# A change to a kernel

A Trainium2 kernel in Tile for eight cores. Each change is traced through the code before it is run; then its result is given, and at the end why.

## The inputs

From the reference program:

~~~python
kernel_name = 'mk_conv_preact_d1_conv_nchw128_fff1d3'
_drawn_inputs = setup_float32
def setup_float32(seed: int = 0):
    np.random.seed(seed)
    _w = jnp.asarray
    def _rec_inputs():
        import jax
        import jax.numpy as jnp
        _gk = jax.random.key(0)
        x = -0.0003972 + 0.9999 * jax.random.normal(jax.random.fold_in(_gk, 1), (64, 128, 64, 25), jnp.float32)
        return x
    x = _rec_inputs()
    def _L0_conv_setup():
        import jax, jax.numpy as jnp
        import numpy as np
        N_HEAD = 8
        key = jax.random.key(0)
        ks = jax.random.split(key, 5)
        N, C, T, V = (64, 128, 64, 25)
        x = jax.random.normal(ks[0], (N, C, T, V), dtype=jnp.float32)
        Wa = jax.random.normal(ks[1], (C, C), dtype=jnp.float32) * (1.0 / np.sqrt(C))
        ba = jax.random.normal(ks[2], (C,), dtype=jnp.float32) * 0.01
        Wp = jax.random.normal(ks[3], (C, C), dtype=jnp.float32) * (1.0 / np.sqrt(C))
        bp = jax.random.normal(ks[4], (C,), dtype=jnp.float32) * 0.01
        temp = jnp.ones((N_HEAD, 1), dtype=jnp.float32)
        denom_bias = jnp.zeros((N_HEAD, 1, 1), dtype=jnp.float32)
        return {'x': x, 'Wa': Wa, 'ba': ba, 'Wp': Wp, 'bp': bp, 'temp': temp, 'denom_bias': denom_bias}
    _L0_conv_all = _L0_conv_setup()
    _L0_conv_in = {k: v for k, v in _L0_conv_all.items() if k in ('Wa', 'ba', 'Wp', 'bp', 'temp', 'denom_bias', )}
    del _L0_conv_all
    return {
        "x": x,
        "L0_conv_Wa": _L0_conv_in["Wa"],
        "L0_conv_ba": _L0_conv_in["ba"],
        "L0_conv_Wp": _L0_conv_in["Wp"],
        "L0_conv_bp": _L0_conv_in["bp"],
        "L0_conv_temp": _L0_conv_in["temp"],
        "L0_conv_denom_bias": _L0_conv_in["denom_bias"],
    }
def setup_float32(seed=0):
    import zlib
    import numpy as np
    out = dict(_drawn_inputs(seed))
    spreads = {'L0_conv_temp': (1.0, 0.6), 'L0_conv_denom_bias': (0.0, 2.0)}
    factors = {'L0_conv_Wa': 25.622, 'L0_conv_ba': 200.0, 'L0_conv_Wp': 25.876, 'L0_conv_bp': 8.0}
    for name, (base, spread) in spreads.items():
        noise = np.random.default_rng([zlib.crc32(name.encode()), seed]).standard_normal(out[name].shape)
        drawn = base * np.exp(spread * noise) if base else spread * noise
        out[name] = jnp.asarray(drawn.astype(out[name].dtype))
    for name, factor in factors.items():
        out[name] = (out[name] * factor).astype(out[name].dtype)
    return out
def setup_inputs():
    return {k: jnp.asarray(v).astype(jnp.bfloat16) for k, v in setup_float32(0).items()}
~~~

## The kernel

This version passes the check below. Parts that the changes do not touch are left out, as marked.

~~~python
import numpy as np
import ml_dtypes
from concourse import mybir, bass
from concourse.libnrt import PhysicalAddress, get_dma_mask_from_physical, logical_to_physical_core_id
BF = mybir.dt.bfloat16
F32 = mybir.dt.float32
F16 = mybir.dt.float16
A = mybir.AluOpType
AF = mybir.ActivationFunctionType
AX = mybir.AxisListType.X
EPS_DEN = 1e-8
NB = 13
T = 1600
HALF = [(0, 6), (6, 13)]
LO = [0, 768]
LEN = [768, 832]
RING = 3
PERIOD = 232.9
CHOICE = dict(
    xn='20111000', sqA='22012110', evA='11010010', sqB='00221101', evB='11001000', cr='01000001', sq1='11010101',
    q='10010011', prA='11011000', prB='00000000', pr0='10101111', qT='00010000', cr2='11101110', yA='00001000',
    fA='01001000', gA='00000000', yB='01010000', fB='11110000', gB='00100100')
FIRST = dict(
    bn0=621.5, bn1=930.9, bn2=-96.4, bn3=337.2, f0=-10.9, f1=686.7, f2=-103.4, f3=550.2, f4=-628.1, xn=-22.6,
    WA=-548.5, wA=-244.0, sqA=73.4, TA=454.9, evA=-419.5, WB=-431.9, wB=-28.4, sqB=62.9, TB=84.0, evB=-41.4,
    triA=-249.9, sumA=-130.7, sumB=-177.5, split=-132.4, turn=220.9, cr=-145.3, carA=-21.5, triB=-196.9,
    carB=168.3, lnA=102.2, invA=327.9, mulA=657.0, lnB=5.4, invB=-563.0, mulB=215.3, lgA=393.8, lgB=-131.8,
    sq1=361.5, max0=-347.6, max1=180.6, max2=399.6, max3=22.3, e=-434.6, q=74.7, C=-55.7, d=173.9, lnd=8.1,
    prA=246.9, prB=102.1, pr0=442.3, q2=890.9, qt=400.3, qT=-182.2, triA2=-107.1, sumA2=88.0, sumB2=313.1,
    split2=-255.0, turn2=-147.0, cr2=-24.8, carA2=-263.4, triB2=-60.5, carB2=125.2, ldA=20.7, selA=334.9,
    rA=-461.2, yA=5.1, oA=-308.7, fA=-676.5, gA=-20.0, ldB=-189.3, selB=459.8, rB=-637.2, yB=192.3, oB=84.5,
    fB=396.3, gB=848.5, X=42.3, wait=344.4, N=-286.4, XA=247.3, XB=115.0)
LAG = 0.2
class Plan:
    def __init__(self, pools):
        self.jobs, self.names, self.pools = [], {}, dict(pools)
    def add(self, name, engine, time, after, run, take=None, give=None, at=0.0, rank=0.0):
        kind, s = name.rsplit(".", 1)
        options = engine if isinstance(engine, dict) else {engine: time}
        engine = list(options)[int(CHOICE.get(kind, "0" * 8)[int(s)])]
        job = dict(name=name, kind=kind, engine=engine, time=options[engine], run=run, take=take, options=options,
                   give=give, at=at, rank=rank, after=[self.names[a] for a in after if a in self.names], users=[])
        for a in job["after"]:
            a["users"].append(job)
        self.jobs.append(job)
        self.names[name] = job
    def order(self):
        tail = {}
        for job in reversed(self.jobs):
            tail[job["name"]] = job["time"] + max([tail[u["name"]] + LAG for u in job["users"]], default=0.0)
        key = lambda job: job["rank"] + FIRST.get(job["kind"], -tail[job["name"]])
        free = dict(self.pools)
        engine_free = {}
        left = list(self.jobs)
        done, now, placed, gives = {}, 0.0, [], []
        while left:
            for t, kind in [g for g in gives if g[0] <= now]:
                free[kind] += 1
            gives = [g for g in gives if g[0] > now]
            moved, next_time = False, float("inf")
            for job in sorted(left, key=key):
                if any(a["name"] not in done for a in job["after"]):
                    continue
                engine = job["engine"]
                ready = max([job["at"], engine_free.get(engine, 0.0)] + [
                    done[a["name"]][0] + (LAG if done[a["name"]][1] != engine else 0.06) for a in job["after"]])
                if ready > now + 1e-9:
                    next_time = min(next_time, ready)
                    continue
                if job["take"] and not free[job["take"]]:
                    continue
                if job["take"]:
                    free[job["take"]] -= 1
                end = now + job["time"]
                engine_free[engine] = end
                done[job["name"]] = (end, engine)
                if job["give"]:
                    gives.append((end + LAG, job["give"]))
                placed.append((now, job, engine))
                left.remove(job)
                moved = True
                break
            if not moved:
                next_time = min([next_time] + [g[0] for g in gives])
                assert next_time < float("inf"), [job["name"] for job in left[:9]]
                now = next_time
        return placed
def input_shard_spec():
    return {"x": (("core_a", "core_b", "hbm"), None, None, None)}
def blk_tokens(b):
    return (1472, 1600) if b == 12 else (128 * b, 128 * b + 128)
def const_bf16():
    i = np.arange(128)
    eye = np.eye(128)
    tri = (i[:, None] <= i[None, :]).astype(np.float32)
    late = (i[:, None] >= 64).astype(np.float32)
    head = (i[:, None] // 16 == np.arange(8)[None, :]).astype(np.float32)
    cols = [eye, tri, tri * late, np.ones((128, 128)), np.ones((128, 128)) * late, head]
    return np.concatenate(cols, axis=1).astype(ml_dtypes.bfloat16)
def const_carry():
    cm = np.zeros((128, T), np.float32)
    t = np.arange(T)
    for k in range(12):
        cm[k] = cm[32 + k] = t >= 128 * (k + 1)
    return cm.astype(ml_dtypes.bfloat16)
def const_select():
    m = np.zeros((NB + 1, 8, NB, 8, 16), np.float32)
    for b in range(NB):
        for h in range(8):
            m[b, h, b, h] = -1.0
            m[NB, h, b, h] = 1.0
    return m.reshape(112, NB * 128).astype(np.float16)
def const_f32():
    i = np.arange(128)
    eye = np.eye(128)
    avg = (i[:, None] // 4 == i[None, :] // 4) * 0.25
    return np.concatenate([eye, avg, np.ones((128, 128))], axis=1).astype(np.float32)
def kernel(tc, ins, outs):
    nc = tc.nc
    ctx = nc.allow_low_precision(reason="bf16 operands of fp32 accumulations")
    with ctx:
        _kernel(tc, nc, ins, outs)
def _kernel(tc, nc, ins, outs):
    V, S, G, PE = nc.vector, nc.scalar, nc.gpsimd, nc.tensor
# ... lines 125 to 130 left out
    with tc.sbuf_pool(name="const", bufs=1) as cp, \
# ... lines 132 to 136 left out
        xs = [cp.tile([128, T], BF, name=f"x{s}") for s in range(8)]
        land = [lp.tile([128, 7, T], BF, name=f"land{k}") for k in range(RING)]
        cb = cp.tile([128, 5 * 128 + 8], BF, name="cb")
        cf = cp.tile([128, 384], F32, name="cf")
        cm = cp.tile([128, T], BF, name="cm")
        sel = cp.tile([112, NB, 128], F16, name="sel")
        wa_n = cp.tile([128, 128], BF, name="wa_n")
        wp_n = cp.tile([128, 128], BF, name="wp_n")
        vec = cp.tile([128, 2], BF, name="vec")
        tmpb = cp.tile([128, 8], BF, name="tmpb")
# ... lines 147 to 159 left out
        eye, tri, tri12, ones, ones64 = (cb[:, 128 * k:128 * k + 128] for k in range(5))
        eyef, avgf, onesf = (cf[:, 128 * k:128 * k + 128] for k in range(3))
        waT = cp.tile([128, 128], BF, name="waT")
        wpT = cp.tile([128, 128], BF, name="wpT")
        tb = cp.tile([128, 8], BF, name="tb")
        bias = cp.tile([128, 2], F32, name="bias")
        t0 = smp.tile([128, 1024], BF, name="T", tag="s")
        PE.transpose(t0[:, 0:128], wa_n[:], eye)
        PE.transpose(t0[:, 128:256], wp_n[:], eye)
        V.tensor_copy(out=waT[:], in_=t0[:, 0:128])
        V.tensor_scalar(out=wpT[:], in0=t0[:, 128:256], scalar1=-1.0, scalar2=None, op0=A.mult)
        V.tensor_tensor(out=tb[:], in0=tmpb[:], in1=cb[:, 640:648], op=A.mult)
        V.tensor_copy(out=bias[:, 1:2], in_=vec[:, 1:2])
        s0 = smp.tile([128, 512], F32, name="sm", tag="s")
        PE.matmul(s0[:, 0:1], lhsT=waT[:], rhs=vec[:, 1:2], start=True, stop=True)
        V.tensor_tensor(out=bias[:, 0:1], in0=vec[:, 0:1], in1=s0[:, 0:1], op=A.subtract)
        crs = [cp.tile([128, 128], BF, name=f"cr{k}") for k in range(4)]
        hls = [cp.tile([128, 44], BF, name=f"hl{k}") for k in range(4)]
        for c in crs + hls:
            V.memset(c[:], 0.0)
        eyeh = cp.tile([128, 128], F16, name="eyeh")
        V.tensor_copy(out=eyeh[:], in_=eye)
        def copy(engine, out, in_):
            if engine == "act":
                S.activation(out=out, in_=in_, func=AF.Identity)
            else:
                V.tensor_copy(out=out, in_=in_)
        epsb = cp.tile([128, 1], F32, name="epsb")
        V.memset(epsb[:], 1e-5)
        tinyb = cp.tile([128, 1], F32, name="tinyb")
        V.memset(tinyb[:], 1e-18)
        mvs = cp.tile([128, 8, 2], F32, name="mvs")
        rs = cp.tile([128, 2, 8], F32, name="rs")
        qs = [cp.tile([128, NB + 1, 8], F32, name=f"q{k}") for k in range(3)]
        for q in qs:
            V.memset(q[:, NB], 0.0)
        SL = [slice(LO[h], LO[h] + LEN[h]) for h in range(2)]
        ENG = dict(dve=V, pool=G, act=S)
        plan = Plan(dict(big=3, s=2))
        def add_stats(s):
            t = {}
            for k in range(4):
                def run(engine, k=k):
                    if k == 0:
                        t["st"] = wp.tile([128, 4, 6], F32, name="st", bufs=3)
                    V.bn_stats(out=t["st"][:, k], in_=xs[s][:, 400 * k:400 * k + 400])
                    if k == 3:
                        V.bn_aggr(out=mvs[:, s], in_=t["st"][:])
                plan.add(f"bn{k}.{s}", "dve", 0.485 + 0.1 * (k == 3), [f"bn{k - 1}.{s}"] if k else [], run,
                         at=1.4 + 0.3 * k if s == 0 else 4.0 + 1.25 * s, rank=PERIOD * s)
        def add_norm(a, z):
            n = z - a
            mean, var = mvs[:, a:z, 0], mvs[:, a:z, 1]
            t = {}
            def f0(engine):
                m2 = t["m2"] = wp.tile([128, 6], F32, name="m2")
                V.tensor_tensor(out=m2[:, 0:n], in0=mean, in1=mean, op=A.mult)
                V.tensor_tensor(out=var, in0=var, in1=m2[:, 0:n], op=A.add)
            def f1(engine):
                p = t["p"] = smp.tile([128, 512], F32, name="avg", tag="s")
                PE.matmul(p[:, 0:2 * n], lhsT=avgf, rhs=mvs[:, a:z].rearrange("p s k -> p (s k)"),
                          start=True, stop=True)
            def f2(engine):
                m2, g = t["m2"], wp.tile([128, 6, 2], F32, name="g")
                t["g"] = g
                V.tensor_copy(out=g[:, 0:n].rearrange("p s k -> p (s k)"), in_=t["p"][:, 0:2 * n])
                V.tensor_tensor(out=m2[:, 0:n], in0=g[:, 0:n, 0], in1=g[:, 0:n, 0], op=A.mult)
                V.tensor_tensor(out=m2[:, 0:n], in0=g[:, 0:n, 1], in1=m2[:, 0:n], op=A.subtract)
            def f3(engine):
                m2 = t["m2"]
                S.activation(out=m2[:, 0:n], in_=m2[:, 0:n], func=AF.Ln, bias=epsb[:])
                S.activation(out=rs[:, 0, a:z], in_=m2[:, 0:n], func=AF.Exp, scale=-0.5)
            def f4(engine):
                m2, g = t["m2"], t["g"]
                V.tensor_tensor(out=m2[:, 0:n], in0=g[:, 0:n, 0], in1=rs[:, 0, a:z], op=A.mult)
                V.tensor_scalar(out=rs[:, 1, a:z], in0=m2[:, 0:n], scalar1=-1.0, scalar2=bias[:, 1:2],
                                op0=A.mult, op1=A.add)
            last = [f"bn3.{s}" for s in range(a, z)]
            r = PERIOD * a
            plan.add(f"f0.{a}", "dve", 0.33, last, f0, rank=r)
            plan.add(f"f1.{a}", "pe", 0.1, [f"f0.{a}"], f1, take="s", rank=r)
            plan.add(f"f2.{a}", "dve", 0.46, [f"f1.{a}"], f2, give="s", rank=r)
            plan.add(f"f3.{a}", "act", 0.43, [f"f2.{a}"], f3, rank=r)
            for s in range(a, z):
                plan.add(f"f4.{s}", "dve", 0.33 if s == a else 0.001, [f"f3.{a}"], f4 if s == a else lambda engine: None,
                         rank=r)
        def add_sample(s):
            t = {}
            r = PERIOD * s
            b_of = [range(*HALF[h]) for h in range(2)]
            def add(name, engine, time, after, run, **kw):
                plan.add(f"{name}.{s}", engine, time, [a if "." in a else f"{a}.{s}" for a in after], run, rank=r, **kw)
            def before(k, *names):
                return [f"{n}.{s - k}" for n in names]
            def pad(p):
                return [p[:, c0:min(c0 + 512, 1024)] for c0 in (0, 512)]
            def xn(engine):
                t["xn"] = wp.tile([128, T], BF, name="xn", bufs=5)
# ... lines 258 to 261 left out
                    ENG[engine].tensor_scalar(out=t["xn"][:], in0=xs[s][:], scalar1=rs[:, 0, s:s + 1],
                                              scalar2=rs[:, 1, s:s + 1], op0=A.mult, op1=A.add)
            add("xn", dict(pool=1.65, dve=0.65, act=1.6), 0, ["f4"] + before(5, "oA", "oB"), xn)
            def wmat(h):
                def run(engine):
                    p = t["w", h] = bigp.tile([128, 1024], F32, name="big")
                    for c0 in range(0, LEN[h], 512):
                        n = min(512, LEN[h] - c0)
                        a = LO[h] + c0
                        PE.matmul(p[:, c0:c0 + n], lhsT=waT[:], rhs=t["xn"][:, a:a + n], start=True, stop=True)
                return run
            def wout(h):
                def run(engine):
                    if "w" not in t:
                        t["w"] = wp.tile([128, T], BF, name="w", bufs=4)
                    S.activation(out=t["w"][:, SL[h]], in_=t["w", h][:, 0:LEN[h]], func=AF.Identity, bias=bias[:, 0:1])
                return run
            def square(h):
                def run(engine):
                    if "sq" not in t:
                        t["sq"] = wp.tile([128, T], BF, name="sq", bufs=3)
                    w = t["w"][:, SL[h]]
                    if engine == "act":
                        S.activation(out=t["sq"][:, SL[h]], in_=w, func=AF.Square)
                    else:
                        ENG[engine].tensor_tensor(out=t["sq"][:, SL[h]], in0=w, in1=w, op=A.mult)
                return run
            def transposes(h):
                def run(engine):
                    tp = t["T", h] = smp.tile([128, 1024], BF, name="T", tag="s")
                    for b in b_of[h]:
                        a, z = blk_tokens(b)
                        c0 = 128 * (b - HALF[h][0])
                        PE.transpose(tp[:, c0:c0 + 128], t["sq"][:, a:z], eye)
                return run
            def evacuate(h):
                def run(engine):
                    if "sqT" not in t:
                        t["sqT"] = wp.tile([128, NB, 128], BF, name="sqT")
                    b0, b1 = HALF[h]
                    src = t["T", h][:, 0:128 * (b1 - b0)].rearrange("p (b c) -> p b c", c=128)
                    copy(engine, t["sqT"][:, b0:b1], src)
                return run
            for h, H in enumerate("AB"):
                add("W" + H, "pe", 0.42, ["xn"], wmat(h), take="big")
                add("w" + H, "act", (0.79, 0.84)[h], ["W" + H] + before(4, "yA", "yB"), wout(h), give="big")
                add("sq" + H, dict(pool=(1.6, 1.72)[h], dve=(0.47, 0.5)[h], act=(0.84, 0.9)[h]), 0, ["w" + H] + before(3, "mulA", "mulB"),
                    square(h))
                add("T" + H, "pe", 0.44, ["sq" + H], transposes(h), take="s")
                add("ev" + H, dict(dve=(0.47, 0.53)[h], act=(0.69, 0.8)[h]), 0, ["T" + H] + before(2, "triA", "sumB", "triB", "sq1"),
                    evacuate(h), give="s")
            def first_half(key):
                def run(engine):
                    p = t[key, 0] = bigp.tile([128, 1024], F32, name="big")
                    for b in b_of[0]:
                        PE.matmul(p[:, 128 * b:128 * b + 128], lhsT=t[key][:, b], rhs=tri, start=b % 4 == 0, stop=False,
                                  skip_group_check=True)
                return run
            def sums(key, h):
                def run(engine):
                    for b in range(6 * h, 6 * h + 6):
                        PE.matmul(t[key, 0][:, 1008 + b:1009 + b], lhsT=t[key][:, b], rhs=ones[:, 0:1], start=False,
                                  stop=False, skip_group_check=True)
                return run
            def split(key, hl):
                def run(engine):
                    sums = t[key, 0][:, 1008:1020]
                    V.tensor_copy(out=hl[:, 0:12], in_=sums)
                    V.tensor_tensor(out=hl[:, 32:44], in0=sums, in1=hl[:, 0:12], op=A.subtract)
                return run
            def turn_sums(key, hl):
                def run(engine):
                    PE.matmul(t[key, 0][0:44, 768:896], lhsT=hl[:], rhs=eye, start=False, stop=False,
                              skip_group_check=True)
                return run
            def copy_sums(key, cr):
                def run(engine):
                    copy(engine, cr[0:44, :], t[key, 0][0:44, 768:896])
                return run
            def second_half(key):
                def run(engine):
                    p = t[key, 1] = bigp.tile([128, 1024], F32, name="big")
                    for b in b_of[1]:
                        c0 = 128 * (b - 6)
                        w = 64 if b == 12 else 128
                        m = tri12[:, 64:128] if b == 12 else tri
                        PE.matmul(p[:, c0:c0 + w], lhsT=t[key][:, b], rhs=m, start=c0 % 512 == 0, stop=False,
                                  skip_group_check=True)
                return run
            def carry(key, cr, h):
                def run(engine):
                    for c0 in range(0, LEN[h], 512):
                        w = min(512, LEN[h] - c0)
                        PE.matmul(t[key, h][:, c0:c0 + w], lhsT=cr[:], rhs=cm[:, LO[h] + c0:LO[h] + c0 + w],
                                  start=False, stop=True, skip_group_check=True)
                return run
            def add_cumsum(key, u, k, inA, inB):
                add("triA" + u, "pe", 0.4, inA, first_half(key), take="big")
                add("sumA" + u, "pe", 0.16, ["triA" + u], sums(key, 0))
                add("sumB" + u, "pe", 0.16, ["sumA" + u] + inB, sums(key, 1))
                add("split" + u, "dve", 0.3, ["sumB" + u] + before(2, "turn" + u), split(key, hls[k]))
                add("turn" + u, "pe", 0.12, ["split" + u], turn_sums(key, hls[k]))
                add("cr" + u, dict(dve=0.2, act=0.17), 0, ["turn" + u] + before(2, "carA" + u, "carB" + u),
                    copy_sums(key, crs[k]))
                add("carA" + u, "pe", 0.4, ["cr" + u], carry(key, crs[k], 0))
                add("triB" + u, "pe", 0.45, inB, second_half(key), take="big")
                add("carB" + u, "pe", 0.43, ["cr" + u, "triB" + u], carry(key, crs[k], 1))
            add_cumsum("sqT", "", 2 * (s % 2), ["evA"], ["evB"])
            def log(h):
                def run(engine):
                    t["l", h] = wp.tile([128, 832], F32, name="l")
                    S.activation(out=t["l", h][:, 0:LEN[h]], in_=t["sqT", h][:, 0:LEN[h]], func=AF.Ln, bias=tinyb[:])
                return run
            def inverse(h):
                def run(engine):
                    if "ratio" not in t:
                        t["ratio"] = wp.tile([128, T], BF, name="ratio")
                    S.activation(out=t["ratio"][:, SL[h]], in_=t["l", h][:, 0:LEN[h]], func=AF.Exp, scale=-1.0)
                return run
            def ratio(h):
                def run(engine):
                    x = t["ratio"][:, SL[h]]
                    V.tensor_scalar(out=x, in0=x, scalar1=1e12, scalar2=None, op0=A.min)
                    V.tensor_tensor(out=x, in0=x, in1=t["sq"][:, SL[h]], op=A.mult)
                return run
            def logits(h):
                def run(engine):
                    if h == 0:
                        t["sm"] = smp.tile([128, 512], F32, name="sm", tag="s")
                    for b in b_of[h]:
                        a, z = blk_tokens(b)
                        PE.matmul(t["sm"][:, 8 * b:8 * b + 8], lhsT=t["ratio"][:, a:z], rhs=tb[:], start=b == 0,
                                  stop=False, skip_group_check=True)
                return run
            for h, H in enumerate("AB"):
                add("ln" + H, "act", 0.84, ["car" + H], log(h), give="big")
                add("inv" + H, "act", 0.79, ["ln" + H] + before(2, "lgA", "lgB"), inverse(h))
                add("mul" + H, "dve", (0.87, 0.92)[h], ["inv" + H], ratio(h))
            add("lgA", "pe", 0.15, ["mulA", "mulB"], logits(0), take="s")
            add("lgB", "pe", 0.18, ["lgA"], logits(1))
            def plus1(engine):
                t["sq1"] = wp.tile([128, NB, 128], BF, name="sq1")
                ENG[engine].tensor_scalar(out=t["sq1"][:].rearrange("p b c -> p (b c)"),
                                          in0=t["sqT"][:].rearrange("p b c -> p (b c)"),
                                          scalar1=1.0, scalar2=1.0, op0=A.mult, op1=A.add)
            add("sq1", dict(dve=0.5, pool=1.7), 0, ["evA", "evB"] + before(2, "prA", "prB"), plus1)
            def max0(engine):
                t["mx"] = wp.tile([128, 8], BF, name="mx")
                V.tensor_reduce(out=t["mx"][:], in_=t["sm"][:, 0:104].rearrange("p (b h) -> p h b", h=8), axis=AX, op=A.max)
            def max1(engine):
                PE.matmul(t["sm"][0:8, 256:384], lhsT=t["mx"][:], rhs=eye, start=False, stop=False,
                          skip_group_check=True)
            def max2(engine):
                m8 = wp.tile([8, 1], F32, name="m8")
                t["dg"] = wp.tile([8, 8], BF, name="dg")
                V.tensor_reduce(out=m8[:], in_=t["sm"][0:8, 256:384], axis=AX, op=A.max)
                V.tensor_scalar(out=t["dg"][:], in0=eye[0:8, 0:8], scalar1=m8[:], scalar2=-1.0, op0=A.mult, op1=A.mult)
            def max3(engine):
                PE.matmul(t["sm"][:, 0:104].rearrange("p (b h) -> p b h", h=8), lhsT=ones[0:8, :],
                          rhs=t["dg"][:].unsqueeze(1).to_broadcast([8, NB, 8]), start=False, stop=True,
                          skip_group_check=True)
            def expo(engine):
                t["e"] = wp.tile([128, NB, 8], BF, name="e", bufs=3)
                S.activation(out=t["e"][:].rearrange("p b h -> p (b h)"), in_=t["sm"][:, 0:104], func=AF.Exp)
            def copy_q(engine):
                copy(engine, qs[s % 3][:, 0:NB].rearrange("p b h -> p (b h)"), t["sm"][:, 0:104])
            def total_e(engine):
                p = t["C"] = smp.tile([128, 512], F32, name="C", tag="s")
# ... lines 430 to 436 left out
            def denominators(engine):
                c = t["C"][:, 0:112].rearrange("p (b h) -> p b h", h=8)
                t["ez"] = wp.tile([128, 8], F32, name="ez")
                t["d"] = wp.tile([128, 14, 8], F32, name="d")
                V.tensor_scalar(out=t["ez"][:], in0=c[:, 13], scalar1=EPS_DEN, scalar2=None, op0=A.mult)
                V.tensor_tensor(out=t["d"][:], in0=c, in1=t["ez"][:].unsqueeze(1).to_broadcast([128, 14, 8]), op=A.add)
            def log_d(engine):
                S.activation(out=t["d"][:], in_=t["d"][:], func=AF.Ln)
            add("max0", "dve", 0.18, ["lgB"], max0)
            add("max1", "pe", 0.12, ["max0"], max1)
            add("max2", "dve", 0.46, ["max1"], max2)
            add("max3", "pe", 0.06, ["max2"], max3)
            add("e", "act", 0.16, ["max3"] + before(3, "prA", "prB"), expo)
            add("q", dict(dve=0.18, act=0.2), 0, ["max3", "e"] + before(3, "qt"), copy_q, give="s")
            add("C", "pe", 0.69, ["e"], total_e, take="s")
            add("d", "dve", 0.39, ["C"], denominators, give="s")
            add("lnd", "act", 0.19, ["d"], log_d)
            def products(h):
                def run(engine):
                    if "pr" not in t:
                        t["pr"] = wp.tile([128, NB, 128], BF, name="pr")
                    b0, b1 = HALF[h]
                    n = 8 * (b1 - b0)
                    e = t["e"][:, b0:b1].rearrange("p b h -> p (b h)").unsqueeze(2).to_broadcast([128, n, 16])
                    ENG[engine].tensor_tensor(out=t["pr"][:, b0:b1].rearrange("p b (h d) -> p (b h) d", d=16),
                                              in0=t["sq1"][:, b0:b1].rearrange("p b (h d) -> p (b h) d", d=16),
                                              in1=e, op=A.mult)
                return run
            def plus_eps(engine):
                first = t["pr"][0:1, 0].rearrange("p (h d) -> p h d", d=16)
                ENG[engine].tensor_tensor(out=first, in0=first,
                                          in1=t["ez"][0:1].unsqueeze(2).to_broadcast([1, 8, 16]), op=A.add)
            add("prA", dict(pool=1.42, dve=0.87), 0, ["e", "sq1"] + before(2, "triA2", "triB2", "sumB2"), products(0))
            add("prB", dict(pool=1.64, dve=1.0), 0, ["prA"], products(1))
            add("pr0", dict(pool=0.35, dve=0.2), 0, ["prA", "d"], plus_eps)
            def exponent(engine):
                t["q2"] = wp.tile([128, NB + 1, 8], F16, name="q2")
                V.scalar_tensor_tensor(out=t["q2"][:], in0=qs[s % 3][:], scalar=-1000.0, in1=t["d"][:], op0=A.max,
                                       op1=A.add)
            def turn_q(engine):
                t["qt"] = smp.tile([128, 512], F32, name="qt", tag="s")
                PE.matmul(t["qt"][0:112, 0:128], lhsT=t["q2"][:].rearrange("p b h -> p (b h)"), rhs=eyeh[:], start=True,
                          stop=True)
            def copy_qT(engine):
                t["qT"] = wp.tile([112, 128], F16, name="qT")
                copy(engine, t["qT"][:], t["qt"][0:112, 0:128])
# ... lines 483 to 486 left out
            def log_den(h):
                def run(engine):
                    p = t["pr", h][:, 0:LEN[h]]
                    S.activation(out=p, in_=p, func=AF.Ln)
                return run
            def select(h):
                def run(engine):
                    for b in b_of[h]:
                        c0 = 128 * (b - HALF[h][0])
                        n = 64 if b == 12 else 128
                        PE.matmul(t["pr", h][:, c0:c0 + n], lhsT=sel[:, b], rhs=t["qT"][:, 128 - n:128], start=False,
                                  stop=True, skip_group_check=True)
                return run
            def weight(h):
                def run(engine):
                    t["r", h] = wp.tile([128, 832], BF, name="r2")
                    S.activation(out=t["r", h][:, 0:LEN[h]], in_=t["pr", h][:, 0:LEN[h]], func=AF.Exp, scale=-1.0)
                return run
            def value(h):
                def run(engine):
                    if "y" not in t:
                        t["y"] = wp.tile([128, T], BF, name="y")
                    ENG[engine].tensor_tensor(out=t["y"][:, SL[h]], in0=t["r", h][:, 0:LEN[h]], in1=t["w"][:, SL[h]], op=A.mult)
                return run
            def project(h):
                def run(engine):
                    o = t["o", h] = bigp.tile([128, 1024], F32, name="big")
                    for c0 in range(0, LEN[h], 512):
                        n = min(512, LEN[h] - c0)
                        a = LO[h] + c0
                        PE.matmul(o[:, c0:c0 + n], lhsT=eye, rhs=t["xn"][:, a:a + n], start=True, stop=False)
                        PE.matmul(o[:, c0:c0 + n], lhsT=wpT[:], rhs=t["y"][:, a:a + n], start=False, stop=True)
                return run
            def final(h):
                def run(engine):
                    if engine == "act":
                        t["o2", h] = wp.tile([128, 832], BF, name="o2")
                        S.activation(out=t["o2", h][:, 0:LEN[h]], in_=t["o", h][:, 0:LEN[h]], func=AF.Relu)
                    else:
                        V.scalar_tensor_tensor(out=xs[s][:, SL[h]], in0=t["o", h][:, 0:LEN[h]], scalar=0.0,
                                               in1=xs[s][:, SL[h]], op0=A.max, op1=A.add)
                return run
            def residual(h):
                def run(engine):
                    if ("o2", h) in t:
                        x = xs[s][:, SL[h]]
                        ENG[engine].tensor_tensor(out=x, in0=t["o2", h][:, 0:LEN[h]], in1=x, op=A.add)
# ... lines 534 to 548 left out
        def send(cc, s, h):
# ... lines 550 to 553 left out
            for arm in tc.SwitchCoreId([mybir.EngineType.Pool, mybir.EngineType.SP], n=128):
# ... lines 555 to 570 left out
                else:
                    if s >= RING and not h:
                        cc.wait_inc(free[s - RING], count(0, rank), acquire_for_writing=[place[:, rank - 1]],
                                    block_collective=True)
                    cc.remote_dma(place[:, rank - 1, cols], xs[s][:, cols], remote_sem=sems[rank - 1],
# ... lines 576 to 588 left out
~~~

## The check

Each version is built for the chip and then run in the instruction-level simulator with its race detector on. The run must end, and the outputs must be finite and agree with the reference within bounds. A version can fail by a data race, a semaphore race, a deadlock, NaN or inf, wrong values, a read of memory that it has not written, or a refusal by the build. The simulator fills memory that was never written with NaN and refuses most reads of bytes that still belong to an earlier tile. Tile gives a tile its slot at its first write; tiles of one tag take their slots in the order in which the code first writes them, while other ready work may be reordered; a deadlock over slots is found when the kernel is built.

## Change 1, to the kernel above

~~~diff
--- before.py
+++ after.py
@@ -15,40 +15,65 @@
 LO = [0, 768]
 LEN = [768, 832]
 RING = 3
-PERIOD = 232.9
 CHOICE = dict(
-    xn='20111000', sqA='22012110', evA='11010010', sqB='00221101', evB='11001000', cr='01000001', sq1='11010101',
-    q='10010011', prA='11011000', prB='00000000', pr0='10101111', qT='00010000', cr2='11101110', yA='00001000',
-    fA='01001000', gA='00000000', yB='01010000', fB='11110000', gB='00100100')
-FIRST = dict(
-    bn0=621.5, bn1=930.9, bn2=-96.4, bn3=337.2, f0=-10.9, f1=686.7, f2=-103.4, f3=550.2, f4=-628.1, xn=-22.6,
-    WA=-548.5, wA=-244.0, sqA=73.4, TA=454.9, evA=-419.5, WB=-431.9, wB=-28.4, sqB=62.9, TB=84.0, evB=-41.4,
-    triA=-249.9, sumA=-130.7, sumB=-177.5, split=-132.4, turn=220.9, cr=-145.3, carA=-21.5, triB=-196.9,
-    carB=168.3, lnA=102.2, invA=327.9, mulA=657.0, lnB=5.4, invB=-563.0, mulB=215.3, lgA=393.8, lgB=-131.8,
-    sq1=361.5, max0=-347.6, max1=180.6, max2=399.6, max3=22.3, e=-434.6, q=74.7, C=-55.7, d=173.9, lnd=8.1,
-    prA=246.9, prB=102.1, pr0=442.3, q2=890.9, qt=400.3, qT=-182.2, triA2=-107.1, sumA2=88.0, sumB2=313.1,
-    split2=-255.0, turn2=-147.0, cr2=-24.8, carA2=-263.4, triB2=-60.5, carB2=125.2, ldA=20.7, selA=334.9,
-    rA=-461.2, yA=5.1, oA=-308.7, fA=-676.5, gA=-20.0, ldB=-189.3, selB=459.8, rB=-637.2, yB=192.3, oB=84.5,
-    fB=396.3, gB=848.5, X=42.3, wait=344.4, N=-286.4, XA=247.3, XB=115.0)
+    xn='10100011', sqA='12002000', evA='11000000', sqB='11120101', evB='10010110', sumA='10011000',
+    sumB='11111101', cr='11011001', q='11011101', s1A='11000111', s1B='11011110', prA='00110010', prB='00001011',
+    pr0='10110100', qT='01010100', sumA2='10011010', sumB2='00000110', cr2='10110000', yA='01101000',
+    fA='00000100', gA='11010110', yB='00000000', fB='00000000', gB='11110001')
+PLACE = dict(
+    bn0=(0, 8, 11, 16, 20, 36, 43, 51), bn1=(1, 9, 28, 40, 58, 60, 84, 93), bn2=(2, 12, 32, 47, 63, 75, 88, 101),
+    bn3=(3, 14, 38, 53, 72, 79, 95, 104), f0={0: 4, 1: 19, 2: 106}, f1={0: 5, 1: 21, 2: 112},
+    f2={0: 6, 1: 24, 2: 115}, f3={0: 7, 1: 27, 2: 121}, f4=(10, 31, 126, 130, 129, 132, 131, 133),
+    xn=(13, 34, 135, 146, 136, 217, 289, 356), WA=(15, 55, 141, 162, 152, 273, 309, 402),
+    WB=(17, 45, 145, 167, 178, 241, 369, 436), wA=(18, 68, 148, 168, 156, 281, 315, 411),
+    wB=(22, 50, 151, 174, 188, 248, 376, 441), sqA=(23, 71, 154, 192, 161, 287, 326, 416),
+    TA=(25, 76, 175, 204, 193, 300, 339, 428), sqB=(26, 56, 159, 180, 206, 254, 382, 447),
+    evA=(29, 78, 179, 209, 197, 305, 353, 433), TB=(30, 59, 165, 186, 222, 262, 394, 456),
+    evB=(33, 62, 170, 195, 226, 275, 405, 480), triA=(35, 83, 183, 236, 304, 344, 417, 469),
+    sumA=(37, 87, 187, 238, 307, 352, 420, 479), triB=(39, 66, 181, 214, 288, 365, 432, 494),
+    sumB=(41, 70, 185, 228, 295, 368, 435, 496), s1A=(42, 82, 182, 211, 274, 348, 388, 460),
+    turn=(44, 90, 191, 243, 311, 373, 439, 503), cr=(46, 94, 194, 246, 314, 377, 442, 505),
+    s1B=(48, 65, 172, 202, 260, 335, 410, 483), carA=(49, 96, 196, 249, 316, 378, 444, 509),
+    carB=(52, 97, 201, 251, 319, 380, 446, 511), lnA=(54, 99, 199, 253, 320, 381, 448, 513),
+    lnB=(57, 103, 207, 257, 323, 385, 452, 519), invA=(61, 110, 212, 263, 328, 389, 457, 525),
+    invB=(64, 116, 216, 267, 334, 396, 462, 528), mulA=(67, 119, 219, 284, 340, 403, 468, 530),
+    mulB=(69, 123, 223, 278, 347, 409, 475, 533), lgA=(73, 128, 227, 290, 354, 418, 481, 536),
+    lgB=(74, 137, 229, 292, 355, 421, 482, 538), max0=(77, 140, 232, 294, 359, 423, 485, 540),
+    max1=(80, 144, 233, 296, 362, 424, 487, 541), max2=(81, 147, 237, 299, 364, 427, 490, 544),
+    max3=(85, 155, 239, 303, 367, 431, 492, 547), e=(86, 160, 242, 306, 370, 434, 495, 550),
+    q=(89, 166, 244, 310, 372, 437, 502, 551), prA=(91, 164, 247, 312, 374, 443, 499, 552),
+    C=(92, 171, 245, 313, 375, 440, 500, 553), d=(98, 176, 250, 317, 379, 445, 508, 557),
+    prB=(100, 177, 252, 318, 384, 450, 504, 559), pr0=(102, 189, 256, 321, 390, 451, 514, 561),
+    triA2=(105, 208, 268, 329, 397, 461, 520, 562), lnd=(107, 184, 261, 327, 395, 455, 512, 560),
+    sumA2=(108, 210, 276, 333, 404, 464, 523, 565), triB2=(109, 198, 266, 332, 391, 463, 518, 564),
+    q2=(111, 190, 271, 338, 400, 466, 516, 563), qt=(113, 200, 277, 343, 406, 471, 521, 566),
+    sumB2=(114, 203, 269, 336, 398, 470, 522, 567), turn2=(117, 213, 279, 341, 407, 472, 526, 569),
+    qT=(118, 205, 282, 346, 415, 473, 524, 568), cr2=(120, 215, 280, 345, 408, 474, 527, 570),
+    carB2=(122, 220, 285, 349, 413, 477, 529, 572), carA2=(124, 218, 283, 350, 412, 476, 531, 571),
+    ldB=(125, 224, 291, 351, 419, 484, 532, 574), ldA=(127, 221, 286, 357, 414, 478, 534, 573),
+    selB=(134, 231, 298, 358, 426, 489, 535, 577), rB=(138, 234, 301, 360, 429, 491, 537, 578),
+    selA=(139, 225, 293, 361, 422, 486, 539, 575), rA=(142, 230, 297, 363, 425, 488, 542, 576),
+    yB=(143, 240, 308, 366, 438, 498, 543, 581), oB=(149, 258, 324, 383, 449, 506, 545, 582),
+    yA=(150, 235, 302, 371, 430, 493, 546, 579), fB=(153, 264, 330, 387, 454, 510, 549, 584),
+    oA=(157, 255, 322, 386, 453, 497, 548, 580), gB=(158, 270, 337, 393, 459, 515, 555, 587),
+    fA=(163, 259, 325, 392, 458, 501, 554, 583), gA=(169, 265, 331, 399, 465, 507, 556, 585),
+    X={0: 173, 1: 272, 2: 342, 3: 401, 4: 467, 5: 517, 6: 558}, XA={7: 586}, XB={7: 588})
 LAG = 0.2
 class Plan:
     def __init__(self, pools):
         self.jobs, self.names, self.pools = [], {}, dict(pools)
-    def add(self, name, engine, time, after, run, take=None, give=None, at=0.0, rank=0.0):
+    def add(self, name, engine, time, after, run, take=None, give=None, at=0.0):
         kind, s = name.rsplit(".", 1)
         options = engine if isinstance(engine, dict) else {engine: time}
         engine = list(options)[int(CHOICE.get(kind, "0" * 8)[int(s)])]
-        job = dict(name=name, kind=kind, engine=engine, time=options[engine], run=run, take=take, options=options,
-                   give=give, at=at, rank=rank, after=[self.names[a] for a in after if a in self.names], users=[])
+        job = dict(name=name, kind=kind, engine=engine, time=options[engine], run=run, take=(take or "").split(), options=options,
+                   give=(give or "").split(), at=at, after=[self.names[a] for a in after if a in self.names], users=[])
         for a in job["after"]:
             a["users"].append(job)
         self.jobs.append(job)
         self.names[name] = job
     def order(self):
-        tail = {}
-        for job in reversed(self.jobs):
-            tail[job["name"]] = job["time"] + max([tail[u["name"]] + LAG for u in job["users"]], default=0.0)
-        key = lambda job: job["rank"] + FIRST.get(job["kind"], -tail[job["name"]])
+        key = lambda job: PLACE[job["kind"]][int(job["name"].rsplit(".", 1)[1])]
         free = dict(self.pools)
         engine_free = {}
         left = list(self.jobs)
@@ -67,15 +92,14 @@
                 if ready > now + 1e-9:
                     next_time = min(next_time, ready)
                     continue
-                if job["take"] and not free[job["take"]]:
+                if not all(free[kind] for kind in job["take"]):
                     continue
-                if job["take"]:
-                    free[job["take"]] -= 1
+                for kind in job["take"]:
+                    free[kind] -= 1
                 end = now + job["time"]
                 engine_free[engine] = end
                 done[job["name"]] = (end, engine)
-                if job["give"]:
-                    gives.append((end + LAG, job["give"]))
+                gives += [(end + LAG, kind) for kind in job["give"]]
                 placed.append((now, job, engine))
                 left.remove(job)
                 moved = True
@@ -101,7 +125,7 @@
     cm = np.zeros((128, T), np.float32)
     t = np.arange(T)
     for k in range(12):
-        cm[k] = cm[32 + k] = t >= 128 * (k + 1)
+        cm[k] = t >= 128 * (k + 1)
     return cm.astype(ml_dtypes.bfloat16)
 def const_select():
     m = np.zeros((NB + 1, 8, NB, 8, 16), np.float32)
@@ -174,8 +198,8 @@
         PE.matmul(s0[:, 0:1], lhsT=waT[:], rhs=vec[:, 1:2], start=True, stop=True)
         V.tensor_tensor(out=bias[:, 0:1], in0=vec[:, 0:1], in1=s0[:, 0:1], op=A.subtract)
         crs = [cp.tile([128, 128], BF, name=f"cr{k}") for k in range(4)]
-        hls = [cp.tile([128, 44], BF, name=f"hl{k}") for k in range(4)]
-        for c in crs + hls:
+        tots = [cp.tile([128, 12], BF, name=f"tot{k}") for k in range(4)]
+        for c in crs:
             V.memset(c[:], 0.0)
         eyeh = cp.tile([128, 128], F16, name="eyeh")
         V.tensor_copy(out=eyeh[:], in_=eye)
@@ -195,18 +219,18 @@
             V.memset(q[:, NB], 0.0)
         SL = [slice(LO[h], LO[h] + LEN[h]) for h in range(2)]
         ENG = dict(dve=V, pool=G, act=S)
-        plan = Plan(dict(big=3, s=2))
+        plan = Plan(dict(big=3, s=2, open=1))
         def add_stats(s):
             t = {}
             for k in range(4):
                 def run(engine, k=k):
                     if k == 0:
-                        t["st"] = wp.tile([128, 4, 6], F32, name="st", bufs=3)
+                        t["st"] = wp.tile([128, 4, 6], F32, name="st", bufs=8)
                     V.bn_stats(out=t["st"][:, k], in_=xs[s][:, 400 * k:400 * k + 400])
                     if k == 3:
                         V.bn_aggr(out=mvs[:, s], in_=t["st"][:])
                 plan.add(f"bn{k}.{s}", "dve", 0.485 + 0.1 * (k == 3), [f"bn{k - 1}.{s}"] if k else [], run,
-                         at=1.4 + 0.3 * k if s == 0 else 4.0 + 1.25 * s, rank=PERIOD * s)
+                         at=1.4 + 0.3 * k if s == 0 else 4.0 + 1.25 * s)
         def add_norm(a, z):
             n = z - a
             mean, var = mvs[:, a:z, 0], mvs[:, a:z, 1]
@@ -235,20 +259,17 @@
                 V.tensor_scalar(out=rs[:, 1, a:z], in0=m2[:, 0:n], scalar1=-1.0, scalar2=bias[:, 1:2],
                                 op0=A.mult, op1=A.add)
             last = [f"bn3.{s}" for s in range(a, z)]
-            r = PERIOD * a
-            plan.add(f"f0.{a}", "dve", 0.33, last, f0, rank=r)
-            plan.add(f"f1.{a}", "pe", 0.1, [f"f0.{a}"], f1, take="s", rank=r)
-            plan.add(f"f2.{a}", "dve", 0.46, [f"f1.{a}"], f2, give="s", rank=r)
-            plan.add(f"f3.{a}", "act", 0.43, [f"f2.{a}"], f3, rank=r)
+            plan.add(f"f0.{a}", "dve", 0.33, last, f0)
+            plan.add(f"f1.{a}", "pe", 0.1, [f"f0.{a}"], f1, take="s")
+            plan.add(f"f2.{a}", "dve", 0.46, [f"f1.{a}"], f2, give="s")
+            plan.add(f"f3.{a}", "act", 0.43, [f"f2.{a}"], f3)
             for s in range(a, z):
-                plan.add(f"f4.{s}", "dve", 0.33 if s == a else 0.001, [f"f3.{a}"], f4 if s == a else lambda engine: None,
-                         rank=r)
+                plan.add(f"f4.{s}", "dve", 0.33 if s == a else 0.001, [f"f3.{a}"], f4 if s == a else lambda engine: None)
         def add_sample(s):
             t = {}
-            r = PERIOD * s
             b_of = [range(*HALF[h]) for h in range(2)]
             def add(name, engine, time, after, run, **kw):
-                plan.add(f"{name}.{s}", engine, time, [a if "." in a else f"{a}.{s}" for a in after], run, rank=r, **kw)
+                plan.add(f"{name}.{s}", engine, time, [a if "." in a else f"{a}.{s}" for a in after], run, **kw)
             def before(k, *names):
                 return [f"{n}.{s - k}" for n in names]
             def pad(p):
@@ -297,7 +318,7 @@
             def evacuate(h):
                 def run(engine):
                     if "sqT" not in t:
-                        t["sqT"] = wp.tile([128, NB, 128], BF, name="sqT")
+                        t["sqT"] = wp.tile([128, NB, 128], BF, name="sqT", bufs=3)
                     b0, b1 = HALF[h]
                     src = t["T", h][:, 0:128 * (b1 - b0)].rearrange("p (b c) -> p b c", c=128)
                     copy(engine, t["sqT"][:, b0:b1], src)
@@ -307,8 +328,8 @@
                 add("w" + H, "act", (0.79, 0.84)[h], ["W" + H] + before(4, "yA", "yB"), wout(h), give="big")
                 add("sq" + H, dict(pool=(1.6, 1.72)[h], dve=(0.47, 0.5)[h], act=(0.84, 0.9)[h]), 0, ["w" + H] + before(3, "mulA", "mulB"),
                     square(h))
-                add("T" + H, "pe", 0.44, ["sq" + H], transposes(h), take="s")
-                add("ev" + H, dict(dve=(0.47, 0.53)[h], act=(0.69, 0.8)[h]), 0, ["T" + H] + before(2, "triA", "sumB", "triB", "sq1"),
+                add("T" + H, "pe", 0.44, ["sq" + H] + before(3, "triA", "triB", "prA", "prB"), transposes(h), take="s")
+                add("ev" + H, dict(dve=(0.47, 0.53)[h], act=(0.69, 0.8)[h]), 0, ["T" + H] + before(3, "triA", "triB", "prA", "prB"),
                     evacuate(h), give="s")
             def first_half(key):
                 def run(engine):
@@ -317,26 +338,20 @@
                         PE.matmul(p[:, 128 * b:128 * b + 128], lhsT=t[key][:, b], rhs=tri, start=b % 4 == 0, stop=False,
                                   skip_group_check=True)
                 return run
-            def sums(key, h):
-                def run(engine):
-                    for b in range(6 * h, 6 * h + 6):
-                        PE.matmul(t[key, 0][:, 1008 + b:1009 + b], lhsT=t[key][:, b], rhs=ones[:, 0:1], start=False,
-                                  stop=False, skip_group_check=True)
-                return run
-            def split(key, hl):
-                def run(engine):
-                    sums = t[key, 0][:, 1008:1020]
-                    V.tensor_copy(out=hl[:, 0:12], in_=sums)
-                    V.tensor_tensor(out=hl[:, 32:44], in0=sums, in1=hl[:, 0:12], op=A.subtract)
-                return run
-            def turn_sums(key, hl):
-                def run(engine):
-                    PE.matmul(t[key, 0][0:44, 768:896], lhsT=hl[:], rhs=eye, start=False, stop=False,
+            def sums(key, tot, h):
+                def run(engine):
+                    n = (6, 6)[h]
+                    src = t[key, h][:, 0:128 * n].rearrange("p (b t) -> p b t", t=128)[:, :, 127]
+                    copy(engine, tot[:, 6 * h:6 * h + n], src)
+                return run
+            def turn_sums(key, tot):
+                def run(engine):
+                    PE.matmul(t[key, 0][0:12, 768:896], lhsT=tot[:], rhs=eye, start=False, stop=False,
                               skip_group_check=True)
                 return run
             def copy_sums(key, cr):
                 def run(engine):
-                    copy(engine, cr[0:44, :], t[key, 0][0:44, 768:896])
+                    copy(engine, cr[0:12, :], t[key, 0][0:12, 768:896])
                 return run
             def second_half(key):
                 def run(engine):
@@ -356,16 +371,16 @@
                                   start=False, stop=True, skip_group_check=True)
                 return run
             def add_cumsum(key, u, k, inA, inB):
-                add("triA" + u, "pe", 0.4, inA, first_half(key), take="big")
-                add("sumA" + u, "pe", 0.16, ["triA" + u], sums(key, 0))
-                add("sumB" + u, "pe", 0.16, ["sumA" + u] + inB, sums(key, 1))
-                add("split" + u, "dve", 0.3, ["sumB" + u] + before(2, "turn" + u), split(key, hls[k]))
-                add("turn" + u, "pe", 0.12, ["split" + u], turn_sums(key, hls[k]))
+                small = dict(dve=0.08, act=0.17)
+                add("triA" + u, "pe", 0.4, inA, first_half(key), take="big open")
+                add("sumA" + u, small, 0, ["triA" + u] + before(2, "turn" + u), sums(key, tots[k], 0))
+                add("triB" + u, "pe", 0.45, inB, second_half(key), take="big", give="open")
+                add("sumB" + u, small, 0, ["triB" + u] + before(2, "turn" + u), sums(key, tots[k], 1))
+                add("turn" + u, "pe", 0.12, ["sumA" + u, "sumB" + u], turn_sums(key, tots[k]))
                 add("cr" + u, dict(dve=0.2, act=0.17), 0, ["turn" + u] + before(2, "carA" + u, "carB" + u),
                     copy_sums(key, crs[k]))
                 add("carA" + u, "pe", 0.4, ["cr" + u], carry(key, crs[k], 0))
-                add("triB" + u, "pe", 0.45, inB, second_half(key), take="big")
-                add("carB" + u, "pe", 0.43, ["cr" + u, "triB" + u], carry(key, crs[k], 1))
+                add("carB" + u, "pe", 0.43, ["cr" + u], carry(key, crs[k], 1))
             add_cumsum("sqT", "", 2 * (s % 2), ["evA"], ["evB"])
             def log(h):
                 def run(engine):
@@ -399,12 +414,6 @@
                 add("mul" + H, "dve", (0.87, 0.92)[h], ["inv" + H], ratio(h))
             add("lgA", "pe", 0.15, ["mulA", "mulB"], logits(0), take="s")
             add("lgB", "pe", 0.18, ["lgA"], logits(1))
-            def plus1(engine):
-                t["sq1"] = wp.tile([128, NB, 128], BF, name="sq1")
-                ENG[engine].tensor_scalar(out=t["sq1"][:].rearrange("p b c -> p (b c)"),
-                                          in0=t["sqT"][:].rearrange("p b c -> p (b c)"),
-                                          scalar1=1.0, scalar2=1.0, op0=A.mult, op1=A.add)
-            add("sq1", dict(dve=0.5, pool=1.7), 0, ["evA", "evB"] + before(2, "prA", "prB"), plus1)
             def max0(engine):
                 t["mx"] = wp.tile([128, 8], BF, name="mx")
                 V.tensor_reduce(out=t["mx"][:], in_=t["sm"][:, 0:104].rearrange("p (b h) -> p h b", h=8), axis=AX, op=A.max)
@@ -451,6 +460,16 @@
             add("C", "pe", 0.69, ["e"], total_e, take="s")
             add("d", "dve", 0.39, ["C"], denominators, give="s")
             add("lnd", "act", 0.19, ["d"], log_d)
+            def plus1(h):
+                def run(engine):
+                    if plan.names[f"pr{'AB'[h]}.{s}"]["engine"] == "pool":
+                        if "sq1" not in t:
+                            t["sq1"] = wp.tile([128, NB, 128], BF, name="sq1")
+                        b0, b1 = HALF[h]
+                        ENG[engine].tensor_scalar(out=t["sq1"][:, b0:b1].rearrange("p b c -> p (b c)"),
+                                                  in0=t["sqT"][:, b0:b1].rearrange("p b c -> p (b c)"),
+                                                  scalar1=1.0, scalar2=1.0, op0=A.mult, op1=A.add)
+                return run
             def products(h):
                 def run(engine):
                     if "pr" not in t:
@@ -458,15 +477,24 @@
                     b0, b1 = HALF[h]
                     n = 8 * (b1 - b0)
                     e = t["e"][:, b0:b1].rearrange("p b h -> p (b h)").unsqueeze(2).to_broadcast([128, n, 16])
-                    ENG[engine].tensor_tensor(out=t["pr"][:, b0:b1].rearrange("p b (h d) -> p (b h) d", d=16),
-                                              in0=t["sq1"][:, b0:b1].rearrange("p b (h d) -> p (b h) d", d=16),
-                                              in1=e, op=A.mult)
+                    out = t["pr"][:, b0:b1].rearrange("p b (h d) -> p (b h) d", d=16)
+                    if engine == "pool":
+                        G.tensor_tensor(out=out, in0=t["sq1"][:, b0:b1].rearrange("p b (h d) -> p (b h) d", d=16),
+                                        in1=e, op=A.mult)
+                    else:
+                        V.scalar_tensor_tensor(out=out, in0=t["sqT"][:, b0:b1].rearrange("p b (h d) -> p (b h) d", d=16),
+                                               scalar=1.0, in1=e, op0=A.add, op1=A.mult)
                 return run
             def plus_eps(engine):
                 first = t["pr"][0:1, 0].rearrange("p (h d) -> p h d", d=16)
                 ENG[engine].tensor_tensor(out=first, in0=first,
                                           in1=t["ez"][0:1].unsqueeze(2).to_broadcast([1, 8, 16]), op=A.add)
-            add("prA", dict(pool=1.42, dve=0.87), 0, ["e", "sq1"] + before(2, "triA2", "triB2", "sumB2"), products(0))
+            engine = {H: ("pool", "dve")[int(CHOICE["pr" + H][s])] for H in "AB"}
+            for h, H in enumerate("AB"):
+                on = engine[H] == "pool"
+                add("s1" + H, dict(dve=0.27 * on, pool=(0.72, 0.83)[h] * on), 0, ["ev" + H] + before(2, "prA", "prB"),
+                    plus1(h))
+            add("prA", dict(pool=1.42, dve=0.87), 0, ["e", "s1A", "s1B"] + before(2, "triA2", "triB2"), products(0))
             add("prB", dict(pool=1.64, dve=1.0), 0, ["prA"], products(1))
             add("pr0", dict(pool=0.35, dve=0.2), 0, ["prA", "d"], plus_eps)
             def exponent(engine):
~~~

### Trace

1. The diff, hunk by hunk.
 - `CHOICE` and `PLACE` replace `PERIOD`, `CHOICE` and `FIRST`: engine choice and job order.
 - `Plan.add` and `order`: `take`/`give` become lists, the key comes from `PLACE`, and `rank` goes.
 - `const_carry`: rows 32 to 43 of `cm` become zero.
 - `hls` [128,44] becomes `tots` [128,12]; only `crs` is memset.
 - The plan gains a pool `open=1`; `st` goes to 8 buffers, `sqT` to 3.
 - `T`/`ev` wait on `triA, triB, prA, prB` three samples back.
 - `sums` now copies PSUM columns; `split` is gone; `turn` writes 12 partitions; `triB` moves before `sumB`.
 - `plus1` is split in halves `s1A`/`s1B`, only for pool products; DVE products use `scalar_tensor_tensor`.

2. Does every job find a key? `PLACE[job["kind"]][int(...)]` raises where a kind is missing. The printed kinds bn0..3, f0..f4, xn, W, w, sq, T, ev, tri, sum, turn, cr, car, ln, inv, mul, lg, s1, max0..3, e, q, C, d, lnd, pr, pr0, q2, qt and qT are all there, as are the tail kinds. `f0` has keys 0, 1, 2, and `f4` has eight entries. `wait` and `N` of the old `FIRST` have no entry. Jobs of lines 534 to 548 are left out, so whether such jobs exist is not judged. The old `FIRST.get` tolerated stale names, and the new X, XA, XB entries have exactly the indices 0..6 and 7 of a send plan. The numbers run to 588 like one complete order.

3. Are list tokens right? `(take or "").split()` gives `["big","open"]` for `triA`, `[]` otherwise; `all(free[kind] ...)` tests before any decrement, so no half take. `give="open"` on `triB` returns it after `end + LAG`.

4. Can the planner stick? Where `triA.s` is placed before `triB.s`, it holds one big and an open until `triB.s` has run. `triB.s` needs `evB`, thus `WB`, and one big. The other two bigs are held by W (freed by `w`), by a completed tri pair, or by `o`. A completed pair needs `turn`, `cr`, `car` and `ln` or the select chain, none of which takes open. Without open, three `triA` could fill three bigs; with it, at most one is unpaired as long as no `triB` is placed ahead of its `triA`. For `s=2`: T is freed by `ev`, and `T` now carries the same `before(3, ...)` as `ev`, so no T slot is held while waiting for old products. `sm` waits through `e` on `prA.(s-3)`, which takes no `s` slot, and through `q` on `qt.(s-3)`, which takes one but has a much lower key than `lgA.s` (277 against 418 for s=5). `triB2` waiting for `prB` holds no engine. No cycle shows.

5. Do the work-pool slots follow the order? Each job is run in placed order, so a tile is safe where its predecessor's last reader is placed first. Lines giving the default `wp` depth are left out; two is taken from the `before(2, ...)` lines. `l`: lnA.1 is 99 against invB.0 64; lnA.4 is 320 against invB.3 267; lnA.7 is 513 against invB.6 462. `r2`: rA.1 230 against yA.0 150; rB.7 578 against yA.6 546. `d`: d.2 250 against q2.0 111, d.7 557 against q2.5 466. `qT`: qT.2 282 against selA.0 139, qT.7 568 against selA.5 486. `y`: yA.2 302 against oA.0 157. `PLACE` is a priority, not the final order, but these margins are wide.

6. `sqT` with three slots: sample 3 takes sample 0's slot. Readers of sample 0 are `triA`, `triB`, `s1A` and `s1B`; some later samples add DVE products. `ev` waits on `triA, triB, prA, prB` of s-3, and `prA` follows `["e", "s1A", "s1B"]`. The old ones-matmul reader is gone. Closed.

7. Space: sqT grows by 13·128·2 = 3328 bytes, `st` by five times 96, `hls` to `tots` shrinks. The visible tiles are roughly xs 25600, land 67200, other constants about 13000, and work tiles about 91000 at depth two: near 197000 bytes against the about 208 KiB that the Trainium skill's SBUF page gives as usable. Not within 5 KiB.

8. Is column 127 of each block its total? `first_half` writes block b at 128b with `rhs=tri`, tri[i,j]=1 for i ≤ j, so column 127 sums all 128 rows. h=0 reads columns 127, 255, ..., 767 for blocks 0..5. h=1 reads the same columns of `t[key,1]`, blocks 6..11 at c0 = 0..640. Block 12, at 768, is outside `0:768`. `tot[:, 0:6]` and `tot[:, 6:12]` are both written before `turn`, which follows `sumA` and `sumB`. Nothing of `tots` is read unwritten, so the missing memset matters not.

9. Are the sums read before the carry lands? `carA` and `carB` follow `cr`, which follows `turn`, which follows both sums. `carB` lost its `triB` edge, but `sumB` follows `triB`. Engines are `dict(dve, act)`, both allowed to read PSUM, and the output is SBUF; reading a partial sum in mid-group is allowed by the Trainium skill's PSUM page when synchronised, and Tile orders same-bank accesses of one tensor.

10. Turn's accumulation: `t[key,0][0:12, 768:896]`, `start=False`. This lies in the tile's second bank (columns 512 to 1023). Block 4 has `start` and clears that bank's bits; blocks 4 and 5 set columns 512 to 767 only. Columns 768 to 895 are clear, so the matmul overwrites. The earlier use of columns 1008 to 1019 is gone. `carA` then writes 0..511 and 512..767, whose bits are set, and adds. M=12 sets bits over the quadrant only in columns nobody else uses.

11. Carry rows: `cr[0:12]` rows 0..11 are written, rows 12..127 are zero from the memset. `cm[k]` is 1 from 128(k+1): token 128 gets row 0, token 1599 gets all twelve. `cm` is otherwise zero. Correct sums, no NaN product.

12. Precision: the low part of the totals is dropped. Each total is rounded once to bf16, at most about 0.2 to 0.4 percent; `cr` re-rounds nothing, since the identity matmul reproduces bf16 values exactly. All summands are non-negative, so a prefix has no cancellation and its relative error stays below that. It enters `ratio` (already bf16), the logits, and `ln` of the denominator. Large logits occur at the first tokens, in block 0, with no carry at all; later ratios are small, so absolute logit error is tiny. In y it is comparable with the bf16 rounding of `r2` and `y`. The bounds are not stated; this stays the small risk.

13. Products: prA is DVE for samples 2, 3, 6; prB for 4, 6, 7. For sample 2, prA reads `sqT` by `(sqT+1)*e`, and prB on pool reads `sq1[:, 6:13]`, written by `s1B` since `plan.names["prB.2"]["engine"]` is pool. For sample 6 no `sq1` is created and none read. For sample 0, both halves are written. The local dict `engine` is shadowed by each run's parameter. `scalar_tensor_tensor` has two SBUF inputs, both from partition 0. `pr`'s readers are now only the tri matmuls, covered by `before(2, "triA2", "triB2")`.

14. Lines for the second cumsum call, `total_e` and `send` are left out; no printed line touches their semaphores. `tots[k]` is protected by `before(2, "turn")` and by Tile's tracking.

15. Weighing: no printed line yields a certain fault. The riskiest new access is the strided PSUM read of column 127 before the carry, closed by the `turn` job following `sumA` and `sumB`, and `car` following `cr`. Remaining doubts are the single bf16 total and the exact job list behind `PLACE`. A pass is forecast.

Verdict before the run: it passes the check (chance of passing: 85 in 100).

### Result

The version passed the check.

## Why change 1 passed

A near version deadlocked:

~~~text
concourse.bass_interp.DeadlockException: Deadlock detected!
Tile st_281 (needed by I-282, InstBNStats from kernel.py::229) is waiting for a slot of tag 'st' (without tag= or offset=, a tile's tag is its name) of pool 'work' (bufs=3); all of that tag's slots are held by st_216, st_226, st_236.
If the tiles on a line above must be live at the same time, raise bufs= for their tag or give some of them another tag.
Core 0, ins I-284, InstBNStats from kernel.py::229 deadlocked waiting for instruction I-282, InstBNStats from kernel.py::229 to start in instruction I-284
[cut]
~~~

From that version to this one:

~~~diff
--- before.py
+++ after.py
@@ -226,5 +226,5 @@
                 def run(engine, k=k):
                     if k == 0:
-                        t["st"] = wp.tile([128, 4, 6], F32, name="st", bufs=3)
+                        t["st"] = wp.tile([128, 4, 6], F32, name="st", bufs=8)
                     V.bn_stats(out=t["st"][:, k], in_=xs[s][:, 400 * k:400 * k + 400])
                     if k == 3:
~~~

The weakest point is the `st` tag. `bn0.s` first writes a sample's `st`, and `bn3.s` reads it last, in `V.bn_aggr`. The new `PLACE` opens many samples before closing them: bn0 has 0, 8, 11, 16, 20, 36, 43, 51 and bn3 has 3, 14, 38, 53, 72, 79, 95, 104. `PLACE` is only a priority, but read as the order it has samples 2, 3 and 4 open at 36, where `bn0.5` asks for a fourth slot, yet `bn3.2` comes at 38. At 51 five are open.

With `bufs=3` the tool stopped in a state of this kind: `st_281` found every slot held by `st_216`, `st_226`, `st_236`, and the InstBNStats I-284 waited for I-282 to start. These are likely samples 5 and 2, 3, 4; the message does not name samples. The release lay behind the waiting write.

`bufs=8` gives each of the eight samples its own slot, so no `bn0` waits for a `bn3` in any order. The rule is the message's: tiles of one tag that must be live together need that many `bufs`, or some of them need another tag.

In the earlier kernel the key kept few open: bn1.s (930.9 + 232.9s) ranks before bn0 of sample s+2 (621.5 + 465.8 + 232.9s), and bn2 and bn3 rank earlier still; that version passed with three slots. The near version is a build deadlock; no program reaches a chip.

The trace in hindsight. The forecast was right, but the decisive check was not made. Step 1 notes "`st` goes to 8 buffers" and step 7 counts its 96 bytes each; no step asks why, and step 5 walks `l`, `r2`, `d`, `qT` and `y` without `st`.

Step 13 is false in "`pr`'s readers are now only the tri matmuls": `plus_eps` also reads `first`, part of `t["pr"]`. Its other counts hold.

Step 3 is false in "`[]` otherwise": a job with `take="big"` gets `["big"]` and one with `take="s"` gets `["s"]`; only a job without `take` gets `[]`. Its conclusion, that nothing is half taken, stands.

Step 14 is false as worded in "no printed line touches their semaphores": the printed part of `send` has `cc.wait_inc(free[s - RING], ...)` and `remote_sem=sems[rank - 1]`. It holds only for the lines of the diff.

Step 5 rests on left-out lines for "Each job is run in placed order" and the default depth; step 7's total covers only the visible tiles, at an assumed depth of two; step 12's place of the large logits is a guess.

The pass settles, for this check, the single bf16 total, the `PLACE` job list and the space.

To carry over. When a change reorders jobs that open and close a tile, count from the new order how many tiles of each tag are open at once, for every tag including small statistics tiles, and compare with `bufs`.
